# A change to a kernel

A Trainium2 kernel in raw Bass. Each change is traced through the code before it is run; then its result is given, and at the end why.

## The inputs

From the reference program:

~~~python
kernel_name = 'mk_xattn_ffn_d4_seqx_r8_530e8c'
~~~

The reference program's inputs, by name, type and shape:

~~~text
x: float32 [4, 256, 256]
itok_BxS_13_99985: int32 [4, 256]
ctx_2048: float32 [4, 256, 256]
L0_ffn_w1: float32 [682, 256]
L0_ffn_w3: float32 [682, 256]
L0_ffn_w2: float32 [256, 682]
L1_xattn_w: float32 [256]
L1_xattn_u: float32 [256]
L1_ffn_gate_weight: float32 [64, 256]
L1_ffn_inv_mapping: int32 [8, 8]
L1_ffn_mask_up_W: float32 [8, 256, 8]
L1_ffn_gate_W: float32 [8, 176, 256]
L1_ffn_gate_qa: float32 [8, 8, 8, 256]
L1_ffn_gate_qb: float32 [8, 8, 176, 8]
L1_ffn_gate_scale: float32 [8, 176]
L1_ffn_up_W: float32 [8, 176, 256]
L1_ffn_up_qa: float32 [8, 8, 8, 256]
L1_ffn_up_qb: float32 [8, 8, 176, 8]
L1_ffn_up_scale: float32 [8, 176]
L1_ffn_down_W: float32 [8, 256, 176]
L1_ffn_down_qa: float32 [8, 8, 8, 176]
L1_ffn_down_qb: float32 [8, 8, 256, 8]
L1_ffn_down_scale: float32 [8, 256]
L1_ffn_sh_gate_W: float32 [352, 256]
L1_ffn_sh_up_W: float32 [352, 256]
L1_ffn_sh_down_W: float32 [256, 352]
L2_xattn_Wq: float32 [256, 256]
L2_xattn_bq: float32 [256]
L2_xattn_Wkv: float32 [256, 512]
L2_xattn_bkv: float32 [512]
L2_xattn_Wp: float32 [256, 256]
L2_xattn_bp: float32 [256]
L2_ffn_w1: float32 [704, 256]
L2_ffn_w2: float32 [704, 256]
L2_ffn_w3: float32 [256, 704]
L3_xattn_Wq: float32 [256, 256]
L3_xattn_Wg: float32 [256, 256]
L3_xattn_bg: float32 [256]
L3_xattn_Wkv: float32 [512, 256]
L3_xattn_Wo: float32 [256, 256]
L3_ffn_gate_w: float32 [1024, 256]
L3_ffn_up_w: float32 [1024, 256]
L3_ffn_down_w: float32 [256, 1024]
~~~

## The kernel

This version passes the check below. Parts that the changes do not touch are left out, as marked.

~~~python
from contextlib import ExitStack
import math
import concourse.bass as bass
from concourse import mybir
ALU = mybir.AluOpType
ACT = mybir.ActivationFunctionType
AX = mybir.AxisListType
F32 = mybir.dt.float32
BF16 = mybir.dt.bfloat16
I32 = mybir.dt.int32
I16 = mybir.dt.int16
F16 = mybir.dt.float16
F32R = mybir.dt.float32r
P = 128
D = 256
# ... lines 16 to 19 left out
TT = TOK // P
# ... lines 21 to 33 left out
HEADS = 16
HD = D // HEADS
# ... lines 36 to 44 left out
def build(nc, a, out, stop=None):
# ... lines 46 to 49 left out
    with ExitStack() as ctx:
        def sb(name, shape, dt=F32):
            return ctx.enter_context(nc.sbuf_tensor(name, shape, dt))
        def sem(name):
            return ctx.enter_context(nc.semaphore(name))
        ps = ctx.enter_context(nc.psum_tensor("ps", [P, 8, 512], F32))
# ... lines 56 to 66 left out
        ident_b = sb("ident_b", [P, P], BF16)
# ... lines 68 to 164 left out
                  q=c([BATCH, SEQ + 1]), e1=c([BATCH, SEQ]), e2=c([BATCH, SEQ]), ev=c([BATCH, SEQ]),
                  no=c([BATCH, SEQ]), e3=c([BATCH, SEQ]), e4=c([BATCH, SEQ]), num=c([BATCH, SEQ]),
                  den=c([BATCH, SEQ]))
        c = Cut(0)
        masked = Cut(0)([2, 2, TOK], F32R)
        rt = dict(mx=c([TT]), sum=c([TT]), e=c([TT, NE]), sc=c([TT, NE + 2]), top=c([TT, 8]),
                  mr=c([TT, NE + 2]), wd=c([TT, NE]), wdT=c([TOK]), fl=c([TT, NE]), fm=c([TT, NE]),
                  gmx=c([TT * NF]), gt=c([TT, GATES]))
        moe = dict(xe=xc[:, 0], s=xc[:, 1], h=sq[:, 0, :], pack=sq[:, 1, :], wr=act_buf[:, :, :], sr=hid_buf[:, :, :],
                   aw=c([HALF]), xe_parts=c([TH, 2, KC, HALF], F32R))
        part_weights(slots[0])
        assert c.at / 256 <= 45.25
        c = Cut(0)
        q3 = c([TT, HEADS, 3, HD], BF16)
        k3 = c([TT, HEADS, 3, HD], BF16)
        k_end = c.at / 256
        q_s = c([HEADS, TOK], BF16)
        k_s = c([HEADS, TOK], BF16)
        v_tok = c([TT, D], F16)
        q_tok = c([TT, D])
        k_tok = c([TT, D])
        v_t = xc[:, :, :, :].rearrange("p h k t -> p (h k t)").rearrange("p (k t) -> p k t", k=KC)
        vn_t = sq[:, :, :].rearrange("p k t -> p (k t)").bitcast(BF16).rearrange("p (k t) -> p k t", k=KC)
        att_small = dict(amax=c([TT * HEADS]), inv=c([TT * HEADS]), sq=c([TT, HEADS]), sk=c([TT * HEADS]),
                         z=c([TT, HEADS]), rz=c([HEADS]), nm=c([3]), bias=c([3]), sv=c([KC]), vinv=c([KC]),
                         vmax=c([KC]), bvp=c([KC]), bpp=c([KC]), vout=c([KC]))
        c2 = Cut(0)
        wkv2 = c2([KC, 2 * D])
        wq2 = c2([KC, D])
        bq_row = c2([D], parts=1)
        bk_row = c2([D], parts=1)
        wp2 = hid_buf[:, 1, :].rearrange("p (k n) -> p k n", k=KC)
# ... lines 197 to 203 stand in the diff
        wt_l2 = [c([KC, H2], F32R), c([KC, H2], F32R), c([6, D], F32R)]
        lx_nat = [c([KC, D]), c([KC, D]), c([KC, D]), c([4, D])]
        lx_t = [c([KC, D]), c([KC, D]), c([KC, D]), c([KC, 2 * D])]
        c3 = Cut(c.at / 256)
        xn_parts["l2"] = [c3([KC, TOK], F32R) for _ in range(2)]
        hid_parts["l2"] = c3([3, 2, HALF], F32R)
        assert c3.at / 256 <= late_at
        kf = c([TT, D])
        v1 = c([TT, KC, P + 1])
        lx_min = c([2, D])
        lx_exp = c([2, D])
        bd = c([BATCH, KC, P])
        dd = c([BATCH, KC, P])
        bg = c([KC])
        lx_qmin = c([2, KC, SEQ])
        lx_q = c([2, KC, SEQ])
        lx_gate = c([2, KC, SEQ])
        lx_den = c([KC, SEQ])
        lx_o = c([2, KC, SEQ])
        wt_l3 = [c([KC, H3]), c([KC, H3]), c([8, D])]
        assert c.at / 256 <= late_at
        c = Cut(0)
        mxq = c([8 * D])
        mx_s = c([2, 64])
        xn_tok = c([TT, D])
        xq_t = c([KC, TOK])
        h_tok = c([2, H3])
        h_act = c([H3])
        hq_t = c([2, 8, P])
        x_tok = c([TT, D])
        res = c([2, D])
        dve_step, act_step, pool_step = sem("dve_step"), sem("act_step"), sem("pool_step")
        const_ready = sem("const_ready")
        load = {n: sem("load_" + n) for n in ("ctx", "x", "tid", "l0", "l1", "mu", "wku", "inv", "moe0", "moe1",
                                               "l2w", "l2x", "l2", "l3x", "bg", "l3")}
        turned, evac_act, evac_dve = sem("turned"), sem("evac_act"), sem("evac_dve")
        weights_fixed = sem("weights_fixed")
        x_ready = sem("x_ready")
        ln_mean, ln_xc, ln_sq, ln_var, ln_sd, ln_diag, ln_rows, xn_ready = (sem(n) for n in (
            "ln_mean", "ln_xc", "ln_sq", "ln_var", "ln_sd", "ln_diag", "ln_rows", "xn_ready"))
        hid_ready, act_ready, gated, hid_used, y_ready = (sem(n) for n in (
            "hid_ready", "act_ready", "gated", "hid_used", "y_ready"))
        xn_high, xn_low, hid_high, hid_low = (sem(n) for n in ("xn_high", "xn_low", "hid_high", "hid_low"))
        tern_part, tern_sum = sem("tern_part"), sem("tern_sum")
        mx_step = sem("mx_step")
        exp_in, exp_out = sem("exp_in"), sem("exp_out")
        wk_o, wk_e2, wk_p, wk_num = (sem(n) for n in ("wk_o", "wk_e2", "wk_p", "wk_num"))
        rt_logits, rt_wd, rt_wdt, rt_wdt_sb, rt_flat, rt_gt, rt_gatest, rt_gates_sb = (sem(n) for n in (
            "rt_logits", "rt_wd", "rt_wdt", "rt_wdt_sb", "rt_flat", "rt_gt", "rt_gatest", "rt_gates_sb"))
        moe_masked, moe_fixed, moe_turn_a, moe_turn_d, moe_ev_act, moe_ev_dve, slots_clear = (sem(n) for n in (
            "moe_masked", "moe_fixed", "moe_turn_a", "moe_turn_d", "moe_ev_act", "moe_ev_dve", "slots_clear"))
        moe_xh, moe_xl, moe_high = sem("moe_xh"), sem("moe_xl"), sem("moe_high")
        (moe_mu, moe_wrm, moe_srm, moe_xe, moe_wr, moe_sr, moe_a, moe_aw, moe_h, moe_s, moe_sm, moe_hg, moe_ad,
         moe_awd, moe_y, moe_x) = (sem(n) for n in (
             "moe_mu", "moe_wrm", "moe_srm", "moe_xe", "moe_wr", "moe_sr", "moe_a", "moe_aw", "moe_h", "moe_s",
             "moe_sm", "moe_hg", "moe_ad", "moe_awd", "moe_y", "moe_x"))
# ... lines 260 to 268 stand in the diff
            "lx_kv", "lx_min_r", "lx_exp_r", "lx_kf", "lx_v", "lx_sum", "lx_bd"))
        lx_qg, lx_qmin_r, lx_act, lx_qf, lx_att, lx_or, lx_x = (sem(n) for n in (
            "lx_qg", "lx_qmin_r", "lx_act", "lx_qf", "lx_att", "lx_or", "lx_x"))
        xt_turned, xt_copied, xq_ready, xq_turned, xq_copied = (sem(n) for n in (
            "xt_turned", "xt_copied", "xq_ready", "xq_turned", "xq_copied"))
        res_copied = sem("res_copied")
        m_gu, m_act, m_mul, m_h, m_ht, m_htc, m_o, m_res = (sem(n) for n in (
            "m_gu", "m_act", "m_mul", "m_h", "m_ht", "m_htc", "m_o", "m_res"))
        stored = [sem("stored_even"), sem("stored_odd")]
        groups = []
        def turn_in(rows, nat, dst, wait, fixed):
            full = rows // P
            todo = [(r, 2) for r in range(0, full - 1, 2)]
            if full % 2:
                todo.append((full - 1, 1))
            todo = [(r * P, [P] * n) for r, n in todo]
            if rows % P:
                todo.append((full * P, [rows % P]))
            for r0, ws in todo:
                turns = [(P, w, k * 256 + j * P, nat[0:w, r0 // P + j, k * P:(k + 1) * P])
                         for k in range(KC) for j, w in enumerate(ws)]
                n = sum(ws)
                groups.append((turns, [(dst[:, :, r0:r0 + n], P, 0, 256, n)], wait, fixed))
        def turn_out(cols, nat, dst, wait, fixed):
            full = cols // P
            for c0 in range(0, full, 2):
                n = min(2, full - c0)
                turns = [(P, P, j * 256 + r * P, nat[:, r, (c0 + j) * P:(c0 + j + 1) * P])
                         for j in range(n) for r in range(KC)]
                groups.append((turns, [(dst[:, c0:c0 + n, :], P, 0, 256, 256)], wait, fixed))
            if cols % P:
                w = cols % P
# ... lines 301 to 360 left out
        def copy_out(eng, name, dve, part=None):
            for g in part_of(name, part):
                if by_dve[g] != dve:
                    continue
                eng.wait_ge(turned, g + 1)
                for dst, m, col, step, n in groups[g][1]:
# ... lines 367 to 370 left out
                    else:
                        last = eng.activation(dst, src, ACT.Copy)
                last.then_inc(evac_dve if dve else evac_act, 1)
        def std_ffn(name, wts, h):
            ch = chunks(h)
            return dict(name=name, n=len(ch), rows=[w for _, w in ch],
                        w1=lambda k, i: wts[0][:, k, ch[i][0]:ch[i][0] + ch[i][1]],
                        w3=lambda k, i: wts[1][:, k, ch[i][0]:ch[i][0] + ch[i][1]],
                        w2=lambda i, o: wts[2][0:ch[i][1], i, o * P:(o + 1) * P])
        l0x = dict(name="l0x", n=4 * KC, rows=[P] * 4 * KC,
                   w1=lambda k, i: ctx_t[:, k, i * P:(i + 1) * P], w3=None,
                   w2=lambda i, o: ctx_t[:, i % KC, (i // KC) * SEQ + o * P:(i // KC) * SEQ + (o + 1) * P])
        l0 = std_ffn("l0", wt_l0, H0)
        l1 = std_ffn("l1", wt_l1, H1)
        l2 = std_ffn("l2", wt_l2, H2)
        unit = split_unit = 0
        for s in (l0x, l0, l1, l2):
            s["u0"], s["v0"] = unit, split_unit
            unit += TH * s["n"]
            s["split"] = s["name"] in SPLIT
            if s["split"]:
                split_unit += TH * s["n"]
        LN = dict(l0x=0, l0=1, wkv=2, l1=3, l2x=4, l2=5, l3x=6, l3=7)
        def ln_bank(name, h):
            return 4 if (name, h) in (("l0x", 0), ("l1", 0), ("l1", 1), ("l2", 0)) else 6
        INSIDE = dict(l0x=(("l0x", 1), ("l0", 0)), l0=(("l0", 1), ("wkv", 0)), l1=(None, ("l2x", 0)),
                      l2=(("l2", 1), ("l3x", 0)))
        def ln_steps(n):
            if n < 6:
                return dict(mean=0, xc=0, sq=1, var=1, sd=2, diag=2, rows=2, xn=2, parts=2)
            if n == 6:
                return dict(mean=1, xc=1, sq=2, var=2, sd=3, diag=3, rows=4, xn=5, parts=5)
            return dict(mean=1, xc=1, sq=2, var=3, sd=4, diag=4, rows=5, xn=6, parts=7)
        def head_by_dve(n):
            return n >= 2 * HEADS - 14 and n % 2 == 1
# ... lines 406 to 417 stand in the diff
            sp.dma_start(x_nat, a["x"].rearrange("b (c p) d -> p (b c) d", p=P)).then_inc(load["x"], 16)
            sp.dma_start(ctx_nat, a["ctx_2048"].rearrange("b (c p) d -> p (b c) d", p=P)).then_inc(load["ctx"], 16)
            sp.dma_start(tid, a["itok_BxS_13_99985"].rearrange("b s -> (b s)").partition_broadcast(P)
                         ).then_inc(load["tid"], 16)
            def rows_in(dst, src, s):
                full = src.shape[0] // P
                sp.dma_start(dst[:, 0:full, :], src[0:full * P, :].rearrange("(c p) d -> p c d", p=P)).then_inc(s, 16)
                if src.shape[0] % P:
                    sp.dma_start(dst[0:src.shape[0] % P, full, :], src[full * P:, :]).then_inc(s, 16)
            for w, n in zip(w_l0, ("L0_ffn_w1", "L0_ffn_w3", "L0_ffn_w2")):
                rows_in(w, a[n], load["l0"])
            for w, n in zip(w_l1, ("L1_ffn_sh_gate_W", "L1_ffn_sh_up_W", "L1_ffn_sh_down_W")):
                rows_in(w, a[n], load["l1"])
            sp.dma_start(gw_nat[0:NE, :], a["L1_ffn_gate_weight"]).then_inc(load["mu"], 16)
            for k in range(KC):
                sp.dma_start(mu_nat[:, k], a["L1_ffn_mask_up_W"][:, k * P:(k + 1) * P, :].rearrange("f p k -> p f k")
                             ).then_inc(load["mu"], 16)
            sp.dma_start(inv_row[0:NE], a["L1_ffn_inv_mapping"].rearrange("f k -> (f k)").partition_broadcast(NE)
                         ).then_inc(load["inv"], 16)
            for w, n in zip(w_l2, ("L2_ffn_w1", "L2_ffn_w2", "L2_ffn_w3")):
                rows_in(w, a[n], load["l2"])
            for w, n in zip(w_l3, ("L3_ffn_gate_w", "L3_ffn_up_w", "L3_ffn_down_w")):
                rows_in(w, a[n], load["l3"])
            def load_slot(f, s):
                b = slots[s]
                done = load[f"moe{s}"]
                f1 = bass.ds(f, 1)
                def go(dst, src, columns=False):
                    sp.dma_start(dst, src, allow_slow_non_contiguous=columns).then_inc(done, 16)
                for j, (w, qb, qa, sc) in enumerate((
                        ("L1_ffn_gate_W", "L1_ffn_gate_qb", "L1_ffn_gate_qa", "L1_ffn_gate_scale"),
                        ("L1_ffn_up_W", "L1_ffn_up_qb", "L1_ffn_up_qa", "L1_ffn_up_scale"))):
# ... lines 450 to 459 left out
                down = a["L1_ffn_down_W"][f1].rearrange("f (c p) d -> p (f c) d", p=P)
                go(b["d"][:, :, PACK:], down[:, :, 0:P])
                go(b["d"][:, :, 64:PACK], down[:, :, P:INNER])
                dqa = a["L1_ffn_down_qa"][f1].rearrange("f k r d -> (f k r) d")
                go(b["dqa"][0:64, PACK:], dqa[:, 0:P])
                go(b["dqa"][0:64, 64:PACK], dqa[:, P:INNER])
                for i in range(KC):
                    go(b["d"][:, i, 0:64].rearrange("p (k r) -> p k r", k=NK),
                       a["L1_ffn_down_qb"][f1, :, i * P:(i + 1) * P, :].rearrange("f k p r -> p (f k) r"))
                go(b["s_down"], a["L1_ffn_down_scale"][f1].rearrange("f (c p) -> p (f c)", p=P), True)
            sp.wait_ge(x_ready, 2 * LN["wkv"] + 2)
            for n, d in (("L1_xattn_w", wk["w"]), ("L1_xattn_u", wk["u"])):
                sp.dma_start(d, a[n].rearrange("(k p) -> p k", p=P),
                             allow_slow_non_contiguous=True).then_inc(load["wku"], 16)
            sp.wait_ge(slots_clear, 1)
            load_slot(0, 0)
            load_slot(1, 1)
            with sp.Fori(1, NF // 2) as pair:
                for s in range(2):
                    sp.wait_ge(moe_turn_a, pair * 4 + (2 * s - 2))
                    sp.wait_ge(moe_turn_d, pair * 4 + (2 * s - 2))
                    load_slot(pair * 2 + s, s)
            sp.wait_ge(moe_x, 2 * NF + 1)
            bkv = a["L2_xattn_bkv"]
            for d, w in ((wkv2, a["L2_xattn_Wkv"]), (wq2, a["L2_xattn_Wq"])):
                sp.dma_start(d, w.rearrange("(k p) n -> p k n", p=P)).then_inc(load["l2w"], 16)
            sp.dma_start(bq_row, a["L2_xattn_bq"].unsqueeze(0)).then_inc(load["l2w"], 16)
            sp.dma_start(bk_row, bkv[0:D].unsqueeze(0)).then_inc(load["l2w"], 16)
            sp.wait_ge(x_ready, 2 * LN["l2x"] + 2)
            sp.dma_start(wp2, a["L2_xattn_Wp"].rearrange("(k p) n -> p k n", p=P)).then_inc(load["l2x"], 16)
            sp.dma_start(att_small["bvp"], bkv[D:2 * D].rearrange("(k p) -> p k", p=P),
                             allow_slow_non_contiguous=True).then_inc(load["l2x"], 16)
# ... lines 492 to 502 stand in the diff
            sp.dma_start(bg, a["L3_xattn_bg"].rearrange("(k p) -> p k", p=P),
                             allow_slow_non_contiguous=True).then_inc(load["bg"], 16)
            rows = out.rearrange("b (c p) d -> (b c) p d", p=P)
            for t in range(TT):
                sp.wait_ge(m_res, t + 1)
                sp.dma_start(rows[t], res[:, t % 2, :]).then_inc(stored[t % 2], 16)
            for s in stored:
                sp.wait_ge(s, 16 * TT // 2)
        @block.gpsimd
        def _(pool):
            made = 0
            def step(ins):
                nonlocal made
                made += 1
                ins.then_inc(pool_step, 1)
                pool.wait_ge(pool_step, made)
            step(pool.memset(ones[:, :], 1.0))
            step(pool.memset(mean_w[:, :], 1.0 / D))
            step(pool.memset(eps_col[:, :], LN_EPS))
            step(pool.affine_select(out=ident[:, :], in_=ones[:, :], compare_op=ALU.is_equal, fill=0.0, base=0,
                                    pattern=[[-1, P]], channel_multiplier=1))
            step(pool.tensor_copy(ident_b[:, :], ident[:, :]))
            pool.sem_inc(const_ready, 1)
            hm = head_mask[:, :].rearrange("p (a b) -> p a b", a=P // HD)
            on = ones[:, :].rearrange("p (a b) -> p a b", a=P // HD)
            step(pool.affine_select(out=hm, in_=on, compare_op=ALU.is_ge, fill=0.0, base=0,
                                    pattern=[[-HD, P // HD], [0, HD]], channel_multiplier=1))
            step(pool.affine_select(out=hm, in_=hm, compare_op=ALU.is_ge, fill=0.0, base=HD - 1,
                                    pattern=[[HD, P // HD], [0, HD]], channel_multiplier=-1))
            g0 = group_mask[0:NE, :]
            step(pool.memset(group_mask, 1.0))
            step(pool.affine_select(out=g0, in_=g0, compare_op=ALU.is_ge, fill=0.0, base=0,
# ... lines 535 to 571 left out
        def _(pe):
            def mm(o, l, r, start, stop):
                return pe.matmul(o, l, r, start=start, stop=stop)
            def ln_mean_of(name, h):
# ... lines 576 to 580 left out
                for k in range(KC):
                    last = mm(ps[:, ln_bank(name, h), :], mean_w[:, :], x_t[:, k, tok(h)], k == 0, k == KC - 1)
                last.then_inc(ln_mean, 1)
            def ln_var_of(name, h):
# ... lines 585 to 588 left out
                for j in range(4):
                    for k in range(KC):
                        last = mm(ps[:, ln_bank(name, h) + 1, j:j + 1], sq[:, k, j * P:(j + 1) * P], mean_w[:, 0:1],
                                  k == 0, k == KC - 1)
                last.then_inc(ln_var, 1)
            def ln_rows_of(name, h):
                pe.wait_ge(ln_diag, 2 * LN[name] + h + 1)
                mm(ps[:, ln_bank(name, h) + 1, :], ones[:, :], rsd_diag[:, :, :].rearrange("p a b -> p (a b)"), True,
                   True).then_inc(ln_rows, 1)
            def ffn(s, between=None):
# ... lines 599 to 602 left out
                for h in range(TH):
# ... lines 604 to 610 left out
                    def down(i):
# ... lines 612 to 622 left out
                        for o in range(KC):
                            for part in hid:
                                last = mm(ps[:, 4 + o, :], s["w2"](i, o), part[0:r], i == 0 and part is hid[0],
                                          i == s["n"] - 1 and part is hid[-1])
                        last.then_inc(hid_used, 1)
                    for i in range(s["n"]):
# ... lines 629 to 633 left out
                        for j, w in enumerate([s["w1"], s["w3"]] if s["w3"] else [s["w1"]]):
                            for k in range(KC):
                                for x in xs:
                                    last = mm(ps[0:r, b + j, :], w(k, i), x[:, k, tok(h)], k == 0 and x is xs[0],
# ... lines 638 to 651 left out
            def ternary(n):
# ... lines 653 to 655 left out
                mm(ps[:, 7, 0:6], ones[:, :], tern_s[n - 1][:, 0:6], True, True).then_inc(tern_sum, 1)
# ... lines 657 to 711 left out
            for t in range(TT):
                for k in range(KC):
                    last = mm(ps[:, 0, t * NE:(t + 1) * NE], xn_t[:, k, t * P:(t + 1) * P], gw_t[:, k, :],
# ... lines 715 to 726 left out
            for t in range(TT):
                last = mm(ps[:, 3, t * NE:(t + 1) * NE], rt["wdT"][0:NE, t * P:(t + 1) * P], esel[0:NE, :], True, True)
# ... lines 729 to 734 left out
            def correction(f, s, h):
# ... lines 736 to 742 left out
                mm(ps[:, 7, :], rep_r[0:GATES, :], g[0], True, False)
                mm(ps[:, 7, :], rep_r[0:GATES, :], g[1], False, True).then_inc(moe_wrm, 1)
                for o in range(KC):
                    high, low = (mu_parts[0:GATES, j, o * P:(o + 1) * P] for j in range(2))
                    mm(ps[:, o, :], high, g[0], True, False)
                    mm(ps[:, o, :], high, g[1], False, False)
                    last = mm(ps[:, o, :], low, g[0], False, True)
                last.then_inc(moe_mu, 1)
                pe.wait_ge(moe_wr, n + 1)
                mm(ps[:, 7, :], sc_rep_r[0:GATES, :], g[0], True, False)
                mm(ps[:, 7, :], sc_rep_r[0:GATES, :], g[1], False, True).then_inc(moe_srm, 1)
            def in_parts(o, w, h, start, stop):
                m = w.shape[2] // KC
                for k in range(KC):
                    for i, j in ((0, 0), (0, 1), (1, 0)):
                        last = mm(o, w[:, i, k * m:(k + 1) * m], moe["xe_parts"][:, h, j, k, :],
# ... lines 759 to 767 left out
            def inner(f, s, h, last_expert):
# ... lines 769 to 780 left out
                mm(ps[:, 2, :], b["qbT"][0:64, :], aw[0:64, :], False, True).then_inc(moe_h, 1)
                mm(ps[:, 3, :], b["qbT"][64:128, :], aw[64:128, :], False, True).then_inc(moe_h, 1)
                mm(ps[0:PACK, 4, :], b["qb_restT"], aw, False, True).then_inc(moe_h, 1)
            def down_codes(f, s, h):
                n = f * 2 + h
                pe.wait_ge(moe_hg, n * 2 + 2)
                mm(ps[0:64, 2, :], slots[s]["dqaT"], moe["h"], True, False)
                mm(ps[0:64, 2, :], slots[s]["dqa_restT"][64:PACK, :], moe["pack"][64:PACK, :], False, True
                   ).then_inc(moe_ad, 1)
            def result_first(f, s, h):
                n = f * 2 + h
                pe.wait_ge(moe_x, n + 1)
                for o in range(KC):
                    mm(ps[:, 5 + o, :], slots[s]["dT"][:, o * P:(o + 1) * P], moe["h"], True, False)
            def result_second(f, s, h):
                n = f * 2 + h
                pe.wait_ge(moe_awd, n + 1)
                for o in range(KC):
                    last = mm(ps[:, 5 + o, :], slots[s]["packT"][0:PACK, o * P:(o + 1) * P], moe["pack"][0:PACK, :],
# ... lines 800 to 827 left out
            for n in range(2 * TT):
# ... lines 829 to 839 left out
                for k in range(KC):
                    mm(o, src[:, k, t * P:(t + 1) * P], w[:, k, 0:D], k == 0, False)
                mm(o, ones[0:1, :], row, False, True).then_inc(pj_ready, 1)
            for h in range(TH):
                for o in range(KC):
                    n = 2 * h + o
                    bnk = (4, 5, 6, 7)[n]
                    for k in range(KC):
                        last = mm(ps[:, bnk, :], wkv2[:, k, D + o * P:D + (o + 1) * P], ctx_t[:, k, tok(h)],
                                  k == 0, k == KC - 1)
                    last.then_inc(v_ready, 1)
            for n in range(2 * HEADS):
                src = (k3, q3)[n // HEADS]
                if n % HEADS == 0:
                    pe.wait_ge(qk_split, 2 + 2 * (n // HEADS))
                if n >= 2:
                    pe.wait_ge(head_copied, n - 1)
                else:
                    pe.wait_ge(pj_used, 2 * TT)
                o = ps[:, n % 2, :].bitcast(BF16)
                for t in range(TT):
                    last = pe.transpose(o[0:3 * HD, t * P:(t + 1) * P],
                                        src[:, t, n % HEADS].rearrange("p a b -> p (a b)"), ident_b[:, :])
                last.then_inc(head_turned, 1)
            pe.wait_ge(vn_ready, 1)
            for k in range(KC):
                o = ps[:, 2 + k, :].bitcast(BF16)
                for t in range(TT):
                    last = pe.transpose(o[:, t * P:(t + 1) * P], vn_t[:, k, t * P:(t + 1) * P], ident_b[:, :])
                last.then_inc(vn_turned, 1)
            pe.wait_ge(head_copied, 2 * HEADS)
            pe.wait_ge(v_copied, KC)
            def scores(u):
                t, i = divmod(u, HEADS)
                if u >= 3:
                    pe.wait_ge(att_exp, u - 2)
                for kh in range(2):
# ... lines 877 to 894 stand in the diff
            pe.wait_ge(load["l2x"], 16 * 3)
            for h in range(TH):
                for k in range(KC):
                    for j in range(4):
                        last = pe.transpose(ps[:, 2 * h + k, j * P:(j + 1) * P],
                                            o_tok[:, 4 * h + j, k * P:(k + 1) * P], ident[:, :])
                    last.then_inc(ot_turned, 1)
            for h in range(TH):
                pe.wait_ge(ot_copied, 2 * h + 2)
                for o in range(KC):
                    for k in range(KC):
                        last = mm(ps[:, 4 + 2 * h + o, :], wp2[:, k, o * P:(o + 1) * P], o_t[:, k, tok(h)],
                                  k == 0, k == KC - 1)
                last.then_inc(att_done, 1)
            pe.wait_ge(x_ready, 2 * LN["l2"] + 2)
            ln_mean_of("l2", 0)
            pe_turn(pe, "l2", (0, 2))
            ln_var_of("l2", 0)
            ln_rows_of("l2", 0)
            pe_turn(pe, "l2", (1, 2))
            evacuated(pe, marks["l2"][1])
            ffn(l2)
            pe_turn(pe, "lx")
            evacuated(pe, marks["lx"][1])
            ln_mean_of("l3x", 1)
            for t in range(TT):
                if t == TT // 2:
                    ln_var_of("l3x", 1)
                    ln_rows_of("l3x", 1)
                if t >= 2:
                    pe.wait_ge(lx_kf, t - 1)
                    pe.wait_ge(lx_v, t - 1)
                for j in range(2):
                    for k in range(KC):
                        last = mm(ps[:, 2 * j + t % 2, 0:D], ctx_t[:, k, t * P:(t + 1) * P],
# ... lines 930 to 933 left out
            for b in range(BATCH):
                for m in range(KC):
                    for j in range(2):
                        t = 2 * b + j
                        last = mm(ps[:, b, m * (P + 1):(m + 1) * (P + 1)], kf[:, t, m * P:(m + 1) * P], v1[:, t, m, :],
# ... lines 939 to 944 left out
            def query_and_gate(b):
# ... lines 946 to 948 left out
                for j in range(2):
                    for o in range(KC):
                        for k in range(KC):
                            last = mm(ps[:, j, o * SEQ:(o + 1) * SEQ], lx_t[j][:, k, o * P:(o + 1) * P],
# ... lines 953 to 955 left out
            for b in range(BATCH):
                pe.wait_ge(lx_qf, b + 1)
                for j, w in enumerate((bd, dd)):
                    for m in range(KC):
                        last = mm(ps[:, 2 + j, m * SEQ:(m + 1) * SEQ], w[:, b, m, :], lx_q[:, b % 2, m, :], True, True)
# ... lines 961 to 967 left out
                for o in range(KC):
                    for k in range(KC):
                        last = mm(ps[:, 4, o * SEQ:(o + 1) * SEQ], lx_t[2][:, k, o * P:(o + 1) * P],
# ... lines 971 to 1000 left out
            def gate_up(t):
# ... lines 1002 to 1004 left out
                for i in range(4):
                    j, c2_ = divmod(i, 2)
                    for k in range(KC):
                        last = mm(ps[:, i, :], xq_t[:, k, t * P:(t + 1) * P],
# ... lines 1009 to 1021 left out
            def down(t):
# ... lines 1023 to 1025 left out
                for k in range(8):
                    last = mm(ps[:, 6, 0:D], hq_t[:, t % 2, k, :], wt_l3[2][:, k, :], k == 0, k == 7)
# ... lines 1028 to 1040 left out
        def _(act):
# ... lines 1042 to 1052 left out
            def ln_high(name, h):
                if name in SPLIT:
                    act.wait_ge(xn_ready, 2 * LN[name] + h + 1)
                    act.activation(xn_parts[name][0][:, :, tok(h)], xn_t[:, :, tok(h)], ACT.Copy).then_inc(xn_high, 1)
            def hidden_high(s, h, i):
# ... lines 1058 to 1061 left out
                act.activation(hid_parts[s["name"]][0:r, v % 3, 0, :], hid_buf[0:r, u % 2, :], ACT.Copy
# ... lines 1063 to 1108 left out
            def copy_first(f, s):
                b = slots[s]
                act.wait_ge(moe_turn_a, f * 2 + 1)
                act.activation(b["qaT"][:, 0, :], ps[:, 1, 0:256], ACT.Copy)
                act.activation(b["dqa_restT"][0:PACK], ps[0:PACK, 1, 320:384], ACT.Copy)
                act.activation(b["dqaT"], ps[:, 1, 256:320], ACT.Copy).then_inc(moe_ev_act, 1)
            def copy_second(f, s):
                b = slots[s]
                act.wait_ge(moe_turn_a, f * 2 + 2)
                act.activation(b["restT"][:, 0, :], ps[:, 1, 0:KC * PACK], ACT.Copy)
                act.activation(b["qbT"], ps[:, 1, 256:384], ACT.Copy)
                act.activation(b["qb_restT"], ps[:, 1, 384:384 + PACK], ACT.Copy).then_inc(moe_ev_act, 1)
# ... lines 1121 to 1125 left out
            act.activation(rt["wdT"][0:NE, :].rearrange("p (a b) -> p a b", a=2), ps[0:NE, 1:3, :], ACT.Copy
# ... lines 1127 to 1130 left out
            act.activation(gate_parts[0:GATES, 0, :].rearrange("p (a b) -> p a b", a=2), ps[0:GATES, 1:3, :],
                           ACT.Copy).then_inc(rt_gates_sb, 1)
            def spread(f, s, h):
                n = f * 2 + h
                act.wait_ge(moe_wrm, n + 1)
                act.activation(moe["wr"][:, h, :], ps[:, 7, :], ACT.Copy).then_inc(moe_wr, 1)
                act.wait_ge(moe_srm, n + 1)
                act.activation(moe["sr"][:, h, :], ps[:, 7, :], ACT.Copy).then_inc(moe_sr, 1)
            def x_high(f, s, h):
                act.wait_ge(moe_xe, f * 2 + (h + 1))
                act.activation(moe["xe_parts"][:, h, 0], moe["xe"], ACT.Copy).then_inc(moe_xh, 1)
# ... lines 1142 to 1151 left out
                if not final:
                    (copy_first, copy_second)[h](f + 1, 1 - s)
            spread(0, 0, 0)
            x_high(0, 0, 0)
            with act.Fori(0, NF // 2 - 1) as pair:
                for s in range(2):
                    for h in range(TH):
                        unit(pair * 2 + s, s, h, False)
            for f in (NF - 2, NF - 1):
                for h in range(TH):
                    unit(f, f % 2, h, f == NF - 1)
            ffn(l1, ACT.Silu)
            ln_sq_of("l2x", 1)
            for n in range(2 * TT):
                t = n % TT
                if n == 2:
                    ln_sd_of("l2x", 1)
                act.wait_ge(pj_ready, n + 1)
                if n < TT:
                    act.activation(k_tok[:, t, :], ps[:, n % 4, 0:D], ACT.Copy).then_inc(pj_used, 1)
                else:
                    act.activation(q_tok[:, t, :], ps[:, n % 4, 0:D], ACT.Copy, scale=1.0 / math.sqrt(HD)
                                   ).then_inc(pj_used, 1)
            for n in range(2 * HEADS):
                if not head_by_dve(n):
                    act.wait_ge(head_turned, n + 1)
                    if n and head_by_dve(n - 1):
                        act.wait_ge(head_copied, n)
                    dst = (k_s, q_s)[n // HEADS]
                    act.activation(dst[0:3 * HD, n % HEADS, :], ps[0:3 * HD, n % 2, :].bitcast(BF16), ACT.Copy
                                   ).then_inc(head_copied, 1)
            def exponentials(u):
# ... lines 1184 to 1195 stand in the diff
            ln_high("l2", 0)
            copy_out(act, "l2", False, (1, 2))
            ffn(l2, ACT.Sigmoid)
            copy_out(act, "lx", False)
            ln_sq_of("l3x", 1)
            for t in range(TT):
                if t == TT // 2:
                    ln_sd_of("l3x", 1)
                act.wait_ge(lx_kv, 2 * t + 2)
                act.activation(v1[:, t, :, 0:P], ps[:, 2 + t % 2, 0:D].rearrange("p (m n) -> p m n", m=KC), ACT.Copy
                               ).then_inc(lx_v, 1)
                act.wait_ge(lx_min_r, t + 1)
                if t >= 2:
                    act.wait_ge(lx_kf, t - 1)
                act.activation(lx_exp[:, t % 2, :], lx_min[:, t % 2, :], ACT.Exp).then_inc(lx_exp_r, 1)
            act.wait_ge(load["bg"], 16)
            for b in range(BATCH):
                act.wait_ge(lx_qmin_r, b + 1)
                act.activation(lx_qmin[:, b % 2], lx_qmin[:, b % 2], ACT.Exp).then_inc(lx_act, 1)
                act.wait_ge(lx_qg, 2 * b + 2)
                if b >= 2:
                    act.wait_ge(lx_or, b - 1)
                for o in range(KC):
                    last = act.activation(lx_gate[:, b % 2, o, :], ps[:, 1, o * SEQ:(o + 1) * SEQ], ACT.Sigmoid,
                                          bias=bg[:, o:o + 1])
                last.then_inc(lx_act, 1)
                copy_out(act, "l3", False, (b, BATCH))
            for h in range(TH):
                ln_sq_of("l3", h)
                ln_sd_of("l3", h)
            for n in range(4, 8):
                h, k = divmod(n - 4, 2)
                act.wait_ge(xt_turned, n + 1)
                act.activation(x_tok[:, 4 * h:4 * h + 4, k * P:(k + 1) * P],
                               ps[:, n - 4, :].rearrange("p (t d) -> p t d", t=4), ACT.Copy).then_inc(res_copied, 1)
            for n in range(4):
                h, k = divmod(n, 2)
                act.wait_ge(xq_turned, n + 1)
                act.activation(xq_t[:, k, tok(h)], ps[:, 4 + k, :], ACT.Copy).then_inc(xq_copied, 1)
# ... lines 1235 to 1239 left out
            def hidden_copied(t):
# ... lines 1241 to 1243 left out
                act.activation(hq_t[:, t % 2].rearrange("p a b -> p (a b)").rearrange("p (a b) -> p a b", a=2), ps[:, 4:6, :],
                               ACT.Copy).then_inc(m_htc, 1)
# ... lines 1246 to 1251 left out
        def _(dve):
# ... lines 1253 to 1259 left out
            def b3(v, n):
                return v.unsqueeze(2).to_broadcast([P, v.shape[1], n])
# ... lines 1262 to 1370 left out
            def mx_quant(v, power, scale, back, n, step):
# ... lines 1372 to 1376 left out
                step(TTN(v, v, b3(back, MX_BLOCK), ALU.mult))
# ... lines 1378 to 1381 left out
                return TTN(v, v, b3(scale, MX_BLOCK), ALU.mult)
# ... lines 1383 to 1494 left out
            step(TTN(R["e"], lg, b3(R["mx"], NE), ALU.subtract))
# ... lines 1496 to 1500 left out
            step(TTN(R["sc"][:, :, 0:NE], R["e"], b3(R["sum"], NE), ALU.mult))
# ... lines 1502 to 1515 left out
            step(TTN(fm, fm, b3(R["gmx"], NK), ALU.subtract))
# ... lines 1517 to 1611 left out
            A = att_small
            ln_diag_of("l2x", 1)
            ln_xn_of("l2x", 1)
            def split_heads(is_q, h):
                dve.wait_ge(pj_used, is_q * TT + 4 * h + 4)
                half = slice(4 * HEADS * h, 4 * HEADS * (h + 1))
                s_ = (A["sq"].rearrange("p t h -> p (t h)") if is_q else A["sk"])[:, half]
                amax, inv = A["amax"][:, half], A["inv"][:, half]
                v = (q_tok if is_q else k_tok)[:, 4 * h:4 * h + 4, :].rearrange("p t (h d) -> p (t h) d", d=HD)
# ... lines 1621 to 1624 left out
                step(TTN(v, v, b3(inv, HD), ALU.mult))
# ... lines 1626 to 1629 left out
                else:
                    step(TS(v, v, ROUND, ROUND, ALU.add, ALU.subtract))
                    step(TTN(v, v, b3(s_, HD), ALU.mult))
# ... lines 1633 to 1644 left out
            for h in range(TH):
                for o in range(KC):
                    dve.wait_ge(v_ready, 2 * h + o + 1)
                    step(TS(v_t[:, o, tok(h)], ps[:, 4 + 2 * h + o, :], A["bvp"][:, o:o + 1], None, ALU.add))
            step(dve.tensor_reduce(A["vmax"], v_t, AX.X, ALU.max, apply_absolute_value=True))
            step(TS(A["sv"], A["vmax"], 1.0 / 127.0, 1e-8, ALU.mult, ALU.max))
            step(dve.reciprocal(A["vinv"], A["sv"]))
            for o in range(KC):
                step(TS(v_t[:, o, :], v_t[:, o, :], A["vinv"][:, o:o + 1], ROUND, ALU.mult, ALU.add))
            TS(vn_t, v_t, ROUND, None, ALU.subtract).then_inc(vn_ready, 1)
            for n in range(2 * HEADS):
                if head_by_dve(n):
                    dve.wait_ge(head_turned, n + 1)
                    dve.wait_ge(head_copied, n)
                    dst = (k_s, q_s)[n // HEADS]
                    dve.tensor_copy(dst[0:3 * HD, n % HEADS, :], ps[0:3 * HD, n % 2, :].bitcast(BF16)
                                    ).then_inc(head_copied, 1)
            for k in range(KC):
                dve.wait_ge(vn_turned, k + 1)
                dve.tensor_copy(v_tok[:, :, k * P:(k + 1) * P],
                                ps[:, 2 + k, :].bitcast(BF16).rearrange("p (t d) -> p t d", t=TT)).then_inc(v_copied, 1)
            def row_bias(u):
                t, i = divmod(u, HEADS)
                b = u % 3
                dve.wait_ge(att_s, u + 1)
                dve.tensor_reduce(A["nm"][:, b:b + 1], ps[:, score_banks(u), :], AX.XY, ALU.max, negate=True
                                  ).then_inc(att_max, 1)
                dve.wait_ge(att_max, u + 1)
                TS(A["bias"][:, b:b + 1], A["nm"][:, b:b + 1], A["sq"][:, t, i:i + 1],
                   math.log(255.0), ALU.mult, ALU.add).then_inc(att_bias, 1)
            def tile_out(t):
                dve.wait_ge(att_v, (t + 1) * HEADS)
# ... lines 1677 to 1687 stand in the diff
                h, k = divmod(n, 2)
                dve.wait_ge(ot_turned, n + 1)
                TS(o_t[:, k, tok(h)], ps[:, n, :], A["sv"][:, k:k + 1], None, ALU.mult).then_inc(ot_copied, 1)
            for h in range(TH):
                dve.wait_ge(att_done, h + 1)
                for o in range(KC):
                    last = STT(x_t[:, o, tok(h)], ps[:, 4 + 2 * h + o, :], A["bpp"][:, o:o + 1], x_t[:, o, tok(h)],
                               ALU.add, ALU.add)
                    if o == 0:
                        step(last)
                last.then_inc(x_ready, 1)
            ln_xc_of("l2", 0)
            copy_out(dve, "l2", True, (0, 2))
            ln_diag_of("l2", 0)
            ln_xn_of("l2", 0)
            ln_low("l2", 0)
            copy_out(dve, "l2", True, (1, 2))
            ffn(l2, gate_std)
            copy_out(dve, "lx", True)
            ln_xc_of("l3x", 1)
            step(dve.memset(v1[:, :, :, P:P + 1], 1.0))
            for t in range(TT):
                if t == TT // 2:
                    ln_diag_of("l3x", 1)
                    ln_xn_of("l3x", 1)
                dve.wait_ge(lx_kv, 2 * t + 1)
                if t >= 2:
                    dve.wait_ge(lx_exp_r, t - 1)
                TS(lx_min[:, t % 2, :], ps[:, t % 2, 0:D], 0.0, None, ALU.min).then_inc(lx_min_r, 1)
                dve.wait_ge(lx_exp_r, t + 1)
                STT(kf[:, t, :], ps[:, t % 2, 0:D], 0.0, lx_exp[:, t % 2, :], ALU.max, ALU.add).then_inc(lx_kf, 1)
            for b in range(BATCH):
# ... lines 1720 to 1817 left out
~~~

## The check

Each version is built for the chip and then run in the instruction-level simulator with its race detector on. The run must end, and the outputs must be finite and agree with the reference within bounds. A version can fail by a data race, a semaphore race, a deadlock, NaN or inf, wrong values, a read of memory that it has not written, or a refusal by the build. The simulator fills memory that was never written with NaN and refuses most reads of bytes that still belong to an earlier tile.

## Change 1, to the kernel above

~~~diff
--- before.py
+++ after.py
@@ -197,7 +197,7 @@
         assert c.at / 256 <= late_at
         c2 = Cut(0)
         att_y = xc[:, :, :, :].rearrange("p h k t -> p (h k t)").bitcast(I16).rearrange("p (s t) -> p s t", t=TOK)
-        att_yt = c2([4, TT, P], I16)
+        att_yt = c2([8, TT, P], I16)
         assert c2.at / 256 <= k_end
         o_tok, o_t = q_tok, k_tok.rearrange("p a b -> p (a b)").rearrange("p (k t) -> p k t", k=KC)
         c = Cut(0)
@@ -260,9 +260,10 @@
         pj_ready, pj_used, v_ready, qk_split, head_turned, head_copied = (sem(n) for n in (
             "pj_ready", "pj_used", "v_ready", "qk_split", "head_turned", "head_copied"))
         vn_ready, vn_turned, v_copied = sem("vn_ready"), sem("vn_turned"), sem("v_copied")
-        att_s, att_max, att_bias, att_exp, att_v, att_o_used = (
-            sem(n) for n in ("att_s", "att_max", "att_bias", "att_exp", "att_v", "att_o_used"))
-        att_t = [sem(f"att_t{i}") for i in range(4)]
+        att_s, att_max, att_bias, att_exp, att_v, att_o_used, att_pe_turned, att_pe_copied = (
+            sem(n) for n in ("att_s", "att_max", "att_bias", "att_exp", "att_v", "att_o_used", "att_pe_turned",
+                             "att_pe_copied"))
+        att_t = [sem(f"att_t{i}") for i in range(7)]
         att_rz = sem("att_rz")
         ot_turned, ot_copied, att_done = sem("ot_turned"), sem("ot_copied"), sem("att_done")
         lx_kv, lx_min_r, lx_exp_r, lx_kf, lx_v, lx_sum, lx_bd = (sem(n) for n in (
@@ -406,12 +407,16 @@
         def tok(h):
             return slice(h * HALF, (h + 1) * HALF)
         UNITS = TT * HEADS
-        VALUES_LAG = 4
+        VALUES_LAG = 6
         SUBNORMAL = 2.0 ** 24
         def score_banks(u):
             return slice(2 * (u % 3), 2 * (u % 3) + 2)
+        def by_pe(u):
+            return u % 8 == 7
+        def probs_read(u):
+            return (att_pe_turned, u // 8 + 1) if by_pe(u) else (att_t[u % 8], 16 * (u // 8 + 1))
         def turned_back(u):
-            return att_t[u % 4], 16 * (u // 4 + 1)
+            return (att_pe_copied, u // 8 + 1) if by_pe(u) else (att_t[u % 8], 16 * (u // 8 + 1))
         block = ctx.enter_context(nc.Block())
         @block.sync
         def _(sp):
@@ -492,11 +497,13 @@
             sp.dma_start(att_small["bpp"], a["L2_xattn_bp"].rearrange("(k p) -> p k", p=P),
                              allow_slow_non_contiguous=True).then_inc(load["l2x"], 16)
             for u in range(UNITS):
+                if by_pe(u):
+                    continue
                 sp.wait_ge(att_exp, u + 1)
-                if u >= 4:
-                    sp.wait_ge(att_v, u - 3)
-                sp.dma_start_transpose(att_yt[:, u % 4].bitcast(BF16), att_y[:, u % 4, :].bitcast(BF16)
-                                       ).then_inc(att_t[u % 4], 16)
+                if u >= 8:
+                    sp.wait_ge(att_v, u - 7)
+                sp.dma_start_transpose(att_yt[:, u % 8].bitcast(BF16), att_y[:, u % 4, :].bitcast(BF16)
+                                       ).then_inc(att_t[u % 8], 16)
             sp.wait_ge(x_ready, 2 * LN["l2"] + 2)
             for w, n in zip(lx_nat, ("L3_xattn_Wq", "L3_xattn_Wg", "L3_xattn_Wo", "L3_xattn_Wkv")):
                 rows_in(w, a[n], load["l3x"])
@@ -877,18 +884,29 @@
                     last = mm(ps[:, 2 * (u % 3) + kh, :], q_s[0:3 * HD, i, t * P:(t + 1) * P],
                               k_s[0:3 * HD, i, kh * 512:(kh + 1) * 512], True, True)
                 last.then_inc(att_s, 1)
+            def probs_turned(u):
+                pe.wait_ge(att_exp, u + 1)
+                if u >= 8:
+                    pe.wait_ge(att_pe_copied, u // 8)
+                y = att_y[:, u % 4, :].bitcast(BF16)
+                for k in range(TT):
+                    last = pe.transpose(ps[:, 7, :].bitcast(BF16)[:, k * P:(k + 1) * P], y[:, k * P:(k + 1) * P],
+                                        ident_b[:, :])
+                last.then_inc(att_pe_turned, 1)
             def values(u):
                 t, j = divmod(u, HEADS)
                 pe.wait_ge(*turned_back(u))
-                if j == 0 and t >= 2:
-                    pe.wait_ge(att_o_used, t - 1)
+                if j == 0 and t:
+                    pe.wait_ge(att_o_used, t)
                 for k in range(TT):
-                    last = mm(ps[:, 6 + t % 2, j * HD:(j + 1) * HD], att_yt[:, u % 4, k, :].bitcast(F16),
+                    last = mm(ps[:, 6, j * HD:(j + 1) * HD], att_yt[:, u % 8, k, :].bitcast(F16),
                               v_tok[:, k, j * HD:(j + 1) * HD], k == 0, k == TT - 1)
                 last.then_inc(att_v, 1)
             for u in range(UNITS + VALUES_LAG):
                 if u < UNITS:
                     scores(u)
+                if 3 <= u < UNITS + 3 and by_pe(u - 3):
+                    probs_turned(u - 3)
                 if u >= VALUES_LAG:
                     values(u - VALUES_LAG)
             pe.wait_ge(att_o_used, TT)
@@ -1184,12 +1202,21 @@
                 t, i = divmod(u, HEADS)
                 act.wait_ge(att_bias, u + 1)
                 if u >= 4:
-                    act.wait_ge(*turned_back(u - 4))
+                    act.wait_ge(*probs_read(u - 4))
                 act.activation(att_y[:, u % 4, :].rearrange("p (a b) -> p a b", a=2), ps[:, score_banks(u), :], ACT.Exp,
                                bias=att_small["bias"][:, u % 3:u % 3 + 1], scale=att_small["sq"][:, t, i:i + 1],
                                accum_out=att_small["z"][:, t, i:i + 1]).then_inc(att_exp, 1)
-            for u in range(UNITS):
-                exponentials(u)
+            def probs_copy(u):
+                act.wait_ge(att_pe_turned, u // 8 + 1)
+                if u >= 8:
+                    act.wait_ge(att_v, u - 7)
+                act.activation(att_yt[:, u % 8].rearrange("p a b -> p (a b)"), ps[:, 7, :].bitcast(I16), ACT.Copy
+                               ).then_inc(att_pe_copied, 1)
+            for u in range(UNITS + 2):
+                if u < UNITS:
+                    exponentials(u)
+                if u >= 2 and by_pe(u - 2):
+                    probs_copy(u - 2)
             ln_sq_of("l2", 0)
             copy_out(act, "l2", False, (0, 2))
             ln_sd_of("l2", 0)
@@ -1677,11 +1704,11 @@
                 dve.reciprocal(A["rz"], A["z"][:, t, :]).then_inc(att_rz, 1)
                 dve.wait_ge(att_rz, t + 1)
                 STT(o_tok[:, t, :].rearrange("p (h d) -> p h d", d=HD),
-                    ps[:, 6 + t % 2, 0:D].rearrange("p (h d) -> p h d", d=HD), SUBNORMAL, b3(A["rz"], HD),
+                    ps[:, 6, 0:D].rearrange("p (h d) -> p h d", d=HD), SUBNORMAL, b3(A["rz"], HD),
                     ALU.mult, ALU.mult).then_inc(att_o_used, 1)
             for u in range(UNITS):
                 row_bias(u)
-                if HEADS <= u < UNITS and u % HEADS == HEADS // 2:
+                if HEADS <= u < UNITS and u % HEADS == VALUES_LAG + 1:
                     tile_out(u // HEADS - 1)
             tile_out(TT - 1)
             for n in range(4):
~~~

### Trace

1. The diff, hunk by hunk.
- `att_yt` grows from 4 to 8 slots of `[TT, P]` I16.
- New semaphores `att_pe_turned`, `att_pe_copied`; `att_t` has 7 entries.
- `VALUES_LAG` 4 to 6; `by_pe(u)` is `u % 8 == 7`; new `probs_read`; `turned_back` splits by path.
- SP skips `by_pe` units, writes slot `u % 8`, waits `att_v >= u - 7`.
- PE: new `probs_turned` transposes `att_y` into bank 7; `values` writes bank 6 only, waits `att_o_used >= t`.
- ACT: `exponentials` waits `probs_read(u - 4)`; new `probs_copy` copies bank 7 as I16 into `att_yt`.
- DVE: `tile_out` reads bank 6 and moves from `u % 16 == 8` to `u % 16 == 7`.

2. Shapes and space. Scores cover two halves of 512 keys, so TOK = 1024, TT = 8, HD = 16, UNITS = 128. `q3` and `k3` hold 8·16·3·16 BF16 = 12288 B each, so `k_end` covers 24576 B. `att_yt` is 8·8·128·2 = 16384 B from the same origin, under the bound of the assert. It covers `q3` and the first 4096 B of `k3`. Are those still being read? The first write needs `att_exp >= 1`, which follows `scores(0)`, which follows `pe.wait_ge(head_copied, 2 * HEADS)`; each head copy waited on `head_turned`, the completion of the transposes that read `q3` and `k3`. `q_s` starts at `k_end` and is untouched.

3. Semaphore counts. `att_t[u % 8]` is indexed 0 to 6 only, since slot 7 takes the other branch. Unit u is the (u//8 + 1)-th DMA on its semaphore: u = 0 gives 16, u = 8 gives 32, u = 126 gives 256 on `att_t[6]`. Can two DMAs be in flight on one semaphore? DMA(8) waits `att_v >= 1`, and `values(0)` waited `att_t[0] >= 16`. One at a time. `att_pe_turned` and `att_pe_copied` each count 1 to 16 for u = 7, 15, ..., 127. PE trip 130 issues `probs_turned(127)` (130 < 131); ACT trip 129 issues `probs_copy(127)`.

4. `att_y` slot `u % 4`. Writer: `exponentials(u)`. Reader: the DMA or `probs_turned(u)`, both behind `att_exp >= u + 1`. Overwrite: `exponentials(11)` waits `probs_read(7)` = `att_pe_turned >= 1`, attached to the last transpose. The Trainium skill, "TensorE: Matmul & The Clock Gate", states that matmuls end in program order, so that increment covers all eight. `exponentials(12)` waits `att_t[0] >= 32`, which is DMA(8).

5. `att_yt` slot `u % 8`. DMA(u) and `probs_copy(u)` both wait `att_v >= u - 7`, the completion of `values(u - 8)`, the last reader of that slot. `values(7)` waits `att_pe_copied >= 1`, `values(127)` waits for 16.

6. Bank 7 in the loop. `probs_turned(15)` waits `att_pe_copied >= 1` before overwriting; `probs_copy(15)` waits `att_pe_turned >= 2`. Write and read alternate. Eight transposes of 128 BF16 columns fill 2048 B, so the I16 read of 1024 elements finds every byte written. Before the loop the last reader is the DVE `TS` on `ps[:, 4 + 2 * h + o, :]` at h = 1, o = 1, ahead of `vn_ready`; PE waits `vn_ready >= 1` earlier. After the loop `ps[:, 4 + 2 * h + o, :]` is written after `values(127)` waited for the last copy.

7. Bank 6 with one buffer. `values(16)` waits `att_o_used >= 1`, incremented by the `STT` of `tile_out(0)`, which waited `att_v >= 16`. So the DVE read lies between `values(15)` and `values(16)`. `values(17..31)` follow on PE behind that wait. Each head group starts with `start` on its own columns and ends before the next begins; the Trainium skill, "PSUM — Partial Sum Buffer", states that the start flag clears bits and not data, so finished heads survive, and the transposes clear only bank 7.

8. Deadlock at the tile boundary? PE trip 22 issues `scores(22)`, then `values(16)`, which blocks on `tile_out(0)`. DVE issues `tile_out(0)` at u = 23, since `VALUES_LAG + 1` = 7, and it does so after `row_bias(23)`. `row_bias(23)` waits `att_s >= 24`, that is `scores(23)`, which PE issues in trip 23.

9. The order inside the PE loop decides it. Trip u runs `scores(u)`, then `values(u - 6)`. `values(16)` has `t, j = divmod(16, 16)` = 1, 0, so `if j == 0 and t` holds and `pe.wait_ge(att_o_used, 1)` is issued in trip 16 + 6 = 22. At that point PE has issued `scores(0)` to `scores(22)`, so `att_s` reaches 23 at most. On DVE, the loop runs `row_bias(u)` first: at u = 23, `dve.wait_ge(att_s, u + 1)` asks for 24. The test `u % HEADS == VALUES_LAG + 1` is 23 % 16 = 7, and comes after that wait. The only increment of `att_o_used` in the printed lines is in `tile_out`. The cycle: PE waits `att_o_used >= 1`, DVE cannot reach `tile_out(0)` until `att_s >= 24`, and `scores(23)` stands behind PE's wait. No schedule breaks it.

10. Cross-check with the old constants. With lag 4 and two banks, `values(32)` at trip 36 waited `att_o_used >= 1`, given at u = 24, long before. The single bank moves the wait to trip 22, so `tile_out(0)` is needed no later than after `row_bias(22)`; the code places it one unit later.

11. Is trip 22 reached cleanly? `probs_turned(7)` at trip 10 needs `att_exp >= 8`, already required by `scores(10)` (`u - 2` = 8). ACT order is `exp(9)`, `probs_copy(7)`, `exp(10)`; the copy needs `probs_turned(7)`, which needs only `exp(7)` and the earlier PE work, `values(3)` at trip 9 included. `probs_copy(15)` needs `att_v >= 8`, `values(7)` at trip 13, and `probs_turned(15)` at trip 18, where `scores(18)` needs `exp(15)`. All are met. `values(15)` at trip 21 finds `att_pe_copied` = 2. No earlier stall.

12. Legality and values. The transpose writes BF16 into a bitcast PSUM bank with `ident_b`, unit step and even runs. The ACT copy reads PSUM as I16 and writes I16 to SBUF; 16-bit integers are exact in its FP32 datapath. The I16 probabilities, at most about 255, are subnormal or tiny as BF16 patterns; whether the simulator's transpose keeps those bits the Trainium skill does not say beyond the transpose writing its input dtype uncast. Any such error would show only in the outputs, which are never reached. How `Cut` and the builder treat the operands is not printed.

13. Weighing. The buffer and bank orderings of steps 2 to 7 close. The cycle of step 9 is certain on every schedule, at the first tile boundary: PE stops in `values(16)`, DVE in `row_bias(23)`, and ACT and SP stall behind them. A refusal of the I16 copy by the build or a fault in the transposed bits is only possible. The forecast is a deadlock.

Verdict before the run: it deadlocks (chance of passing: 3 in 100).

### Result

The version deadlocked.

~~~text
DeadlockException: Deadlock detected!
simulate(): machine quiescent with 52 timeline(s) still parked — deadlock:
  core 0 I-2590: parked on SemWait { wait: SyncWait { sync_type: semaphore, id: 199, ant_name: Some("att_o_used"), wait_mode: sem_ge_imm, wait_value: Some(1), wait_reg: None }, receive_overhead_ns: 29 }
  core 0 I-2609: parked on Devic
~~~

## Trying a fix

Step 9 found it: I-2590, parked on `att_o_used` with `wait_value: Some(1)`, is likely the wait of `values(16)`; the second entry is cut at `Devic`. `tile_out` must follow `row_bias(22)`, whose scores precede that wait, so its `VALUES_LAG + 1` becomes `VALUES_LAG`.

~~~diff
--- before.py
+++ after.py
@@ -1709,5 +1709,5 @@
             for u in range(UNITS):
                 row_bias(u)
-                if HEADS <= u < UNITS and u % HEADS == VALUES_LAG + 1:
+                if HEADS <= u < UNITS and u % HEADS == VALUES_LAG:
                     tile_out(u // HEADS - 1)
             tile_out(TT - 1)
~~~

`row_bias(22)` needs `att_s >= 23`, given by `scores(22)` before `values(16)` waits. `tile_out(0)` then needs only `values(15)` from trip 21, so the cycle opens; each later boundary repeats this, up to `tile_out(6)` at u = 118. Counts and space stay as traced. The remaining risk is the untested bank 7 path: the build may refuse the I16 copy, or the transpose may lose subnormal BF16 patterns. Chance of passing: 85 in 100.

The patched version passed the check.

The run confirms the cure in the simulator; it was not run on a chip. Nothing of the change is given up, and the printed code shows no other place to mend. Two wordings need correction. "`tile_out` must follow `row_bias(22)`" is false: by trace any place after `row_bias(18)` to `row_bias(22)` serves, but none after `row_bias(23)`. "the build may refuse the I16 copy" was already excluded: the deadlock came from `simulate()`, after the build.

## Why change 1 failed

The rule comes from the code: an engine cannot pass its own wait, so the reader's release may stand only behind waits that can be met without anything the writer issues after its wait for that release. Before the change the second bank protected these lines: `values` waited `t - 1`, first in trip 36, against `tile_out(0)` at u = 24. A chip would hang too: the Trainium skill, "Debugging Trainium Hangs", names unsatisfiable semaphore waits as a cause.

The trace in hindsight. Step 9 decided it, with the real cause; steps 8 and 10 supplied the counts. Step 2 inferred TOK = 1024 from the score loop, since the defining lines are left out, and relied on `Cut`, which is not printed. The deadlock message shows that the build accepted the I16 copy and that PE reached the wait in `values(16)`, as step 11 traced. The patched version keeps the transpose and the copy, so the doubt of step 12 about the transposed bits is settled for the simulator, within the bounds of the check; on a chip, not run.

To carry over. When a double buffer, such as a pair of PSUM banks, becomes a single one or a pipeline lag changes, find the trip in which the writer waits for the release, and list every wait that stands before the releasing instruction on the reader's queue. Each must be met without any work that the writer issues after that trip's wait; work of the reader's own earlier instructions or of other engines may meet it, if that work does not itself need the writer's later instructions.
